# Reordering the software pipeline of the embed/attention/router couple loop: PE stage order with the matching DVE and ACT sequences

A Trainium2 kernel in raw Bass, reviewed for correctness before it was run.

## The reference

~~~python
import numpy as np
import jax
import jax.numpy as jnp
def _softmax(x, axis=-1):
    return jax.nn.softmax(x, axis=axis)
def _gelu(x):
    return jax.nn.gelu(x, approximate=True)
def _silu(x):
    return jax.nn.silu(x)
def _sigmoid(x):
    return jax.nn.sigmoid(x)
def _layernorm(x, axis=-1, eps=1e-05):
    m = jnp.mean(x, axis=axis, keepdims=True)
    v = jnp.var(x, axis=axis, keepdims=True)
    return (x - m) / jnp.sqrt(v + eps)
def _scatter_add(tgt, idx, src, axis=0):
    return tgt.at[idx].add(src)
def _segment_sum(src, seg, n):
    return jax.ops.segment_sum(src, seg, n)
kernel_name = 'mk_lm_tower_d1_tok_ids768_r4_1a2ed3'
def setup_inputs(seed: int=0):
    np.random.seed(seed)
    _w = jnp.asarray
    def _rec_inputs():
        import jax
        import jax.numpy as jnp
        _rk = jax.random.key(seed)
        x = jax.random.randint(jax.random.fold_in(_rk, 1), (16, 128), 0, 128, jnp.int32)
        mask_BS_i1_0 = jnp.where(jnp.ones((16, 128), dtype=bool), 1, 0).astype(jnp.int32)
        return (x, mask_BS_i1_0)
    x, mask_BS_i1_0 = _rec_inputs()
    def _L0_tok_setup():
        import jax, jax.numpy as jnp
        import numpy as np
        VOCAB = 8000
        D_MODEL = 192
        MAX_LEN = 128
        TYPE_VOCAB = 2
        PADDING_IDX = 1
        LN_EPS = 1e-12
        key = jax.random.key(seed)
        k1, k2, k3, k4, k5, k6 = jax.random.split(key, 6)
        B, S = (8, 1024)
        x = jax.random.randint(k1, (B, S), 0, MAX_LEN, dtype=jnp.int64)
        token_type_ids = jax.random.randint(k2, (B, S), 0, TYPE_VOCAB, dtype=jnp.int64)
        tok_table = jax.random.normal(k3, (VOCAB, D_MODEL), dtype=jnp.float32) * 0.02
        tok_table = tok_table.at[PADDING_IDX].set(0.0)
        pos_table = jax.random.normal(k4, (MAX_LEN, D_MODEL), dtype=jnp.float32) * 0.02
        type_table = jax.random.normal(k5, (TYPE_VOCAB, D_MODEL), dtype=jnp.float32) * 0.02
        gamma = jnp.ones((D_MODEL,), dtype=jnp.float32)
        beta = jnp.zeros((D_MODEL,), dtype=jnp.float32)
        return {'x': x, 'token_type_ids': token_type_ids, 'tok_table': tok_table, 'pos_table': pos_table, 'type_table': type_table, 'gamma': gamma, 'beta': beta}
    _L0_tok_all = _L0_tok_setup()
    _L0_tok_in = {k: v for k, v in _L0_tok_all.items() if k in ('tok_table', 'pos_table', 'type_table', 'gamma', 'beta')}
    del _L0_tok_all
    def _L0_attn_setup():
        import jax, jax.numpy as jnp
        import numpy as np
        import math
        B, L, DM = (4, 512, 192)
        H = 12
        FD = 16
        HD = DM // H
        EPS = 1e-12
        CHUNK = 128
        def taylor_exp(x):
            d = x.shape[-1]
            r2 = math.sqrt(2.0)
            rd = math.sqrt(float(d))
            rrd = math.sqrt(rd)
            x2 = (x[..., :, None] * x[..., None, :]).reshape(x.shape[:-1] + (d * d,)) / r2
            ones = jnp.ones(x.shape[:-1] + (1,), dtype=x.dtype)
            return jnp.concatenate([ones, x / rrd, x2 / rd], axis=-1)
        def linear_attn_causal(q, k, v, eps):
            b, h, l, D = q.shape
            e = v.shape[-1]
            n = l // CHUNK
            qc = q.reshape(b, h, n, CHUNK, D).transpose(2, 0, 1, 3, 4)
            kc = k.reshape(b, h, n, CHUNK, D).transpose(2, 0, 1, 3, 4)
            vc = v.reshape(b, h, n, CHUNK, e).transpose(2, 0, 1, 3, 4)
            mask = jnp.tril(jnp.ones((CHUNK, CHUNK), dtype=q.dtype))
            def step(carry, xs):
                S, s = carry
                qi, ki, vi = xs
                inner = jnp.einsum('bhcd,bhmd->bhcm', qi, ki) * mask
                num = jnp.einsum('bhcd,bhde->bhce', qi, S) + jnp.einsum('bhcm,bhme->bhce', inner, vi)
                den = jnp.einsum('bhcd,bhd->bhc', qi, s) + jnp.einsum('bhcd,bhcd->bhc', qi, jnp.cumsum(ki, axis=2))
                S = S + jnp.einsum('bhcd,bhce->bhde', ki, vi)
                s = s + ki.sum(axis=2)
                return ((S, s), num / (den + eps)[..., None])
            S0 = jnp.zeros((b, h, D, e), dtype=q.dtype)
            s0 = jnp.zeros((b, h, D), dtype=q.dtype)
            _, y = jax.lax.scan(step, (S0, s0), (qc, kc, vc))
            return y.transpose(1, 2, 0, 3, 4).reshape(b, h, l, e)
        key = jax.random.key(seed)
        k0, k1, k2, k3, k4 = jax.random.split(key, 5)
        hidden_states = jax.random.normal(k0, (B, L, DM), dtype=jnp.float32)
        scale = 1.0 / math.sqrt(DM)
        Wq = jax.random.normal(k1, (DM, H * FD), dtype=jnp.float32) * scale
        Wk = jax.random.normal(k2, (DM, H * FD), dtype=jnp.float32) * scale
        Wv = jax.random.normal(k3, (DM, H * HD), dtype=jnp.float32) * scale
        Wo = jax.random.normal(k4, (H * HD, DM), dtype=jnp.float32) * scale
        return {'hidden_states': hidden_states, 'Wq': Wq, 'Wk': Wk, 'Wv': Wv, 'Wo': Wo}
    _L0_attn_all = _L0_attn_setup()
    _L0_attn_in = {k: v for k, v in _L0_attn_all.items() if k in ('Wq', 'Wk', 'Wv', 'Wo')}
    del _L0_attn_all
    def _L0_ffn_setup():
        import jax, jax.numpy as jnp
        import numpy as np
        B, M, D = (32, 196, 192)
        N, P, H = (64, 1, 768)
        EPS = 1e-12
        def _l2norm(v, axis):
            n = jnp.sqrt(jnp.sum(v * v, axis=axis, keepdims=True))
            return v / jnp.maximum(n, EPS)
        key = jax.random.key(seed)
        ks = jax.random.split(key, 7)
        x = jax.random.normal(ks[0], (B, M, D), dtype=jnp.float32)
        phi = jax.random.normal(ks[1], (D, N, P), dtype=jnp.float32) * (1.0 / D ** 0.5)
        scale = jnp.ones((1,), dtype=jnp.float32)
        w1 = jax.random.normal(ks[2], (N, D, H), dtype=jnp.float32) * (1.0 / D ** 0.5)
        b1 = jnp.zeros((N, H), dtype=jnp.float32)
        w2 = jax.random.normal(ks[3], (N, H, D), dtype=jnp.float32) * (1.0 / H ** 0.5)
        b2 = jnp.zeros((N, D), dtype=jnp.float32)
        return {'x': x, 'phi': phi, 'scale': scale, 'w1': w1, 'b1': b1, 'w2': w2, 'b2': b2}
    _L0_ffn_all = _L0_ffn_setup()
    _L0_ffn_in = {k: v for k, v in _L0_ffn_all.items() if k in ('phi', 'scale', 'w1', 'b1', 'w2', 'b2')}
    del _L0_ffn_all
    return {'x': x, 'mask_BS_i1_0': mask_BS_i1_0, 'L0_tok_tok_table': _L0_tok_in['tok_table'], 'L0_tok_pos_table': _L0_tok_in['pos_table'], 'L0_tok_type_table': _L0_tok_in['type_table'], 'L0_tok_gamma': _L0_tok_in['gamma'], 'L0_tok_beta': _L0_tok_in['beta'], 'L0_attn_Wq': _L0_attn_in['Wq'], 'L0_attn_Wk': _L0_attn_in['Wk'], 'L0_attn_Wv': _L0_attn_in['Wv'], 'L0_attn_Wo': _L0_attn_in['Wo'], 'L0_ffn_phi': _L0_ffn_in['phi'], 'L0_ffn_scale': _L0_ffn_in['scale'], 'L0_ffn_w1': _L0_ffn_in['w1'], 'L0_ffn_b1': _L0_ffn_in['b1'], 'L0_ffn_w2': _L0_ffn_in['w2'], 'L0_ffn_b2': _L0_ffn_in['b2']}
def reference(x, mask_BS_i1_0, L0_tok_tok_table, L0_tok_pos_table, L0_tok_type_table, L0_tok_gamma, L0_tok_beta, L0_attn_Wq, L0_attn_Wk, L0_attn_Wv, L0_attn_Wo, L0_ffn_phi, L0_ffn_scale, L0_ffn_w1, L0_ffn_b1, L0_ffn_w2, L0_ffn_b2):
    import jax
    import jax.numpy as jnp
    def _L0_tok_ref(x, token_type_ids, tok_table, pos_table, type_table, gamma, beta):
        import jax, jax.numpy as jnp
        import numpy as np
        VOCAB = 8000
        D_MODEL = 192
        MAX_LEN = 128
        TYPE_VOCAB = 2
        PADDING_IDX = 1
        LN_EPS = 1e-12
        emb = tok_table[x] + pos_table[x] + type_table[token_type_ids]
        mean = jnp.mean(emb, axis=-1, keepdims=True)
        var = jnp.mean(jnp.square(emb - mean), axis=-1, keepdims=True)
        out = (emb - mean) * jax.lax.rsqrt(var + LN_EPS) * gamma + beta
        return out
    def _L0_attn_ref(hidden_states, Wq, Wk, Wv, Wo):
        import jax, jax.numpy as jnp
        import numpy as np
        import math
        B, L, DM = (4, 512, 192)
        H = 12
        FD = 16
        HD = DM // H
        EPS = 1e-12
        CHUNK = 128
        def taylor_exp(x):
            d = x.shape[-1]
            r2 = math.sqrt(2.0)
            rd = math.sqrt(float(d))
            rrd = math.sqrt(rd)
            x2 = (x[..., :, None] * x[..., None, :]).reshape(x.shape[:-1] + (d * d,)) / r2
            ones = jnp.ones(x.shape[:-1] + (1,), dtype=x.dtype)
            return jnp.concatenate([ones, x / rrd, x2 / rd], axis=-1)
        def linear_attn_causal(q, k, v, eps):
            b, h, l, D = q.shape
            e = v.shape[-1]
            n = l // CHUNK
            qc = q.reshape(b, h, n, CHUNK, D).transpose(2, 0, 1, 3, 4)
            kc = k.reshape(b, h, n, CHUNK, D).transpose(2, 0, 1, 3, 4)
            vc = v.reshape(b, h, n, CHUNK, e).transpose(2, 0, 1, 3, 4)
            mask = jnp.tril(jnp.ones((CHUNK, CHUNK), dtype=q.dtype))
            def step(carry, xs):
                S, s = carry
                qi, ki, vi = xs
                inner = jnp.einsum('bhcd,bhmd->bhcm', qi, ki) * mask
                num = jnp.einsum('bhcd,bhde->bhce', qi, S) + jnp.einsum('bhcm,bhme->bhce', inner, vi)
                den = jnp.einsum('bhcd,bhd->bhc', qi, s) + jnp.einsum('bhcd,bhcd->bhc', qi, jnp.cumsum(ki, axis=2))
                S = S + jnp.einsum('bhcd,bhce->bhde', ki, vi)
                s = s + ki.sum(axis=2)
                return ((S, s), num / (den + eps)[..., None])
            S0 = jnp.zeros((b, h, D, e), dtype=q.dtype)
            s0 = jnp.zeros((b, h, D), dtype=q.dtype)
            _, y = jax.lax.scan(step, (S0, s0), (qc, kc, vc))
            return y.transpose(1, 2, 0, 3, 4).reshape(b, h, l, e)
        b, l, _ = hidden_states.shape
        q = (hidden_states @ Wq).reshape(b, l, H, FD).transpose(0, 2, 1, 3)
        k = (hidden_states @ Wk).reshape(b, l, H, FD).transpose(0, 2, 1, 3)
        v = (hidden_states @ Wv).reshape(b, l, H, HD).transpose(0, 2, 1, 3)
        q = taylor_exp(q)
        k = taylor_exp(k)
        y = linear_attn_causal(q, k, v, EPS)
        y = y.transpose(0, 2, 1, 3).reshape(b, l, H * HD)
        return y @ Wo
    def _L0_ffn_ref(x, phi, scale, w1, b1, w2, b2):
        import jax, jax.numpy as jnp
        import numpy as np
        B, M, D = (32, 196, 192)
        N, P, H = (64, 1, 768)
        EPS = 1e-12
        def _l2norm(v, axis):
            n = jnp.sqrt(jnp.sum(v * v, axis=axis, keepdims=True))
            return v / jnp.maximum(n, EPS)
        xn = _l2norm(x, axis=2)
        phin = scale * _l2norm(phi, axis=0)
        logits = jnp.einsum('bmd,dnp->bmnp', xn, phin)
        d = jax.nn.softmax(logits, axis=1)
        b_, m_, n_, p_ = logits.shape
        c = jax.nn.softmax(logits.reshape(b_, m_, n_ * p_), axis=-1).reshape(b_, m_, n_, p_)
        xs = jnp.einsum('bmd,bmnp->bnpd', xn, d)
        h = jax.nn.gelu(jnp.einsum('bnpd,ndh->bnph', xs, w1) + b1[None, :, None, :], approximate=False)
        ys = jnp.einsum('bnph,nhd->bnpd', h, w2) + b2[None, :, None, :]
        y = jnp.einsum('bnpd,bmnp->bmd', ys, c)
        return y
    h = _L0_tok_ref(x, mask_BS_i1_0, L0_tok_tok_table, L0_tok_pos_table, L0_tok_type_table, L0_tok_gamma, L0_tok_beta)
    h = h + _L0_attn_ref(_layernorm(h, axis=-1), L0_attn_Wq, L0_attn_Wk, L0_attn_Wv, L0_attn_Wo)
    h = h + _L0_ffn_ref(_layernorm(h, axis=-1), L0_ffn_phi, L0_ffn_scale, L0_ffn_w1, L0_ffn_b1, L0_ffn_w2, L0_ffn_b2)
    return h
_drawn_inputs = setup_inputs
def setup_inputs(seed=0):
    import zlib
    import numpy as np
    out = dict(_drawn_inputs(seed))
    spreads = {'L0_tok_gamma': (1.0, 0.2),
     'L0_tok_beta': (0.0, 0.1),
     'L0_ffn_b1': (0.0, 0.8),
     'L0_ffn_b2': (0.0, 0.784)}
    factors = {'L0_ffn_phi': 8.0, 'L0_ffn_w1': 8.0, 'L0_ffn_w2': 8.0}
    for name, (base, spread) in spreads.items():
        noise = np.random.default_rng([zlib.crc32(name.encode()), seed]).standard_normal(out[name].shape)
        drawn = base * np.exp(spread * noise) if base else spread * noise
        out[name] = jnp.asarray(drawn.astype(out[name].dtype))
    for name, factor in factors.items():
        out[name] = (out[name] * factor).astype(out[name].dtype)
    return out
~~~

## The kernel before

This version passed the check below.

Parts that the change does not touch are left out, as marked.

~~~python
from contextlib import ExitStack
import concourse.bass as bass
from concourse import mybir
F32 = mybir.dt.float32
I32 = mybir.dt.int32
U32 = mybir.dt.uint32
ACT = mybir.ActivationFunctionType
ALU = mybir.AluOpType
AX = mybir.AxisListType
P = 128
B, S = 16, 128
D = 192
HD = D // 2
H, FD = 12, 16
HH = H // 2
NE, F = 64, 768
NC, J = 8, 2
NPAIR = NE // 2
G = 8
NG = NE // G
EARLY_NE = NE - 2 * G
GP = G // 2
KT1 = 2 * D // P
KT2 = F // P
SLOTS = 2 * GP
W1C = KT1 * F
W2C = 2 * KT2 * D
SLOT = W1C + W2C
LATE = 7620
TABLES = (8000, 128, 2)
MAGIC = float(0x5F3759DF)
PROJECT = ["XT'", "QK0'", "QK1'"]
ORDER = ["S0", "V", "S1", "PV0", "XT'", "YT0", "XN~", "PV1", "LT~", "YN0", "QK0'", "LN~", "WO0", "YT1", "DT~",
         "QK1'", "YN1", "XS~", "WO1", "CT~"]
def shared_uses(order):
    turns = [s for s in order if s[-1] in "'~V"]
    return {s: (n % 2, n // 2) for n, s in enumerate(turns)}, ((len(turns) + 1) // 2, len(turns) // 2)
def tower_kernel(nc, x, types, tok_table, pos_table, type_table, gamma, beta, wq, wk, wv, wo, phi, scale,
                 w1, b1, w2, b2, out):
    with ExitStack() as ctx:
        def sb(name, cols, parts=P):
            return ctx.enter_context(nc.sbuf_tensor(name, [parts, cols], F32))
        def sem(name):
            return ctx.enter_context(nc.semaphore(name))
        ring = sb("ring", SLOTS * SLOT)
        hidden = sb("hidden", B * D)[:, :].rearrange("p (b d) -> p b d", b=B)
        slots_t = sb("slots_t", KT1 * NPAIR * 32)[:, :].rearrange("p (k n c) -> p k n c", k=KT1, n=NPAIR)
        combine_t = sb("combine_t", B * S)[:, :].rearrange("p (b m) -> p b m", b=B)
        ident = sb("ident", P)[:, :]
        b1_t = sb("b1_t", KT2 * NE)[:, :].rearrange("p (t n) -> p t n", t=KT2)
        odd = sb("odd", 1)[:, :].bitcast(I32)
        late = sb("late", LATE)
        def carve(tensor, at, sizes):
            views = []
            for n in sizes:
                views.append(tensor[:, at:at + n])
                at += n
            return views, at
        (slot_out, h_sb, h_t, act_t, staged0, staged1, y_sb0, y_sb1), end = carve(
            late, 0, [B * D, F, F, F, KT1 * GP * 32, KT1 * GP * 32, D, D])
        assert end <= LATE
        slot_out = slot_out.rearrange("p (b d) -> p b d", b=B)
        h_sb = h_sb.rearrange("p (t c) -> p t c", t=KT2)
        h_t = h_t.rearrange("p (t e b) -> p t e b", t=KT2, e=G)
        act_t = act_t.rearrange("p (t r) -> p t r", t=KT2)
        staged = [s.rearrange("p (k n c) -> p k n c", k=KT1, n=GP) for s in (staged0, staged1)]
        y_sb = [y_sb0, y_sb1]
        (last_weights, batch_of_row), end = carve(late, end, [2 * S, B])
        assert end <= LATE
        last_weights = last_weights.rearrange("p (u m) -> p u m", u=2)
        def w1_slot(k):
# ... lines 72 to 77 left out
        EARLY_SLOT = 6
# ... lines 79 to 108 left out
        psum = ctx.enter_context(nc.psum_tensor("psum", [P, 8, 512], F32))
        PV_BANK, Y_BANK, WO_BANK, SHARED_BANK = 3, 4, 5, 6
# ... lines 111 to 136 left out
        shared_free = [sem(f"shared_free{i}") for i in range(2)]
        diag_low = sem("diag_low")
        diag_high = sem("diag_high")
        scores_done = sem("scores_done")
# ... lines 141 to 182 left out
        y_dram = nc.dram_tensor("slot_outputs", [EARLY_NE * B, D], F32, kind="Internal").ap()
        weights_dram = nc.dram_tensor("last_combine_weights", [2 * G, B, S], F32, kind="Internal").ap()
        def order_of(c):
            return PROJECT if c is None else [s for s in ORDER if runs(s, c)]
        def shared(stage, c):
            uses, _ = shared_uses(order_of(c))
# ... lines 189 to 211 left out
        def runs(stage, c):
            if "'" in stage:
                return runs_next(c)
            return runs_prev(c) if "~" in stage else runs_self(c)
        def wait_free(eng, stage, c):
            bank, before = shared(stage, c)
            eng.wait_ge(shared_free[bank], before + 1)
        def diagonal(eng, c, j, g, ready):
            b = c * J + j
            if j == 0:
# ... lines 222 to 224 left out
            eng.tensor_tensor(
                q_diag[0:HD, g], q_t[0:HD, g, j * S:(j + 1) * S].unsqueeze(1).to_broadcast([HD, HH, S]),
                head_mask[0:HD, :].unsqueeze(2).to_broadcast([HD, HH, S]), ALU.mult).then_inc(ready, 1)
        def first(i):
            return type(i) is int and i == 0
# ... lines 230 to 245 left out
        def _(sp):
# ... lines 247 to 272 left out
            load_w2(EARLY_SLOT, w2_pairs[EARLY_SLOT])
            wait_free(sp, "LT~", NC)
            load_w2(SLOTS - 1, w2_pairs[SLOTS - 1])
            wait_free(sp, "CT~", NC)
            sp.dma_start(weights_dram, combine_t[EARLY_NE:NE, :, :]).then_inc(weights_stored, 16)
            sp.wait_ge(weights_stored, 16)
# ... lines 279 to 281 left out
            with sp.Fori(1, NG // 2) as i:
                for u in range(2):
# ... lines 284 to 289 left out
                    for slot in range(GP * u, GP * (u + 1)):
                        k = slot - 3 if slot >= GP * u + 3 else slot + 1
                        sp.wait_ge((w2_loaded if slot >= GP * u + 3 else w1_loaded)[k], 16 * (i + 1))
                        load_w2(slot, w2_pairs[bass.ds(i * SLOTS + slot, 1)].squeeze(0))
            for c in range(NC):
# ... lines 295 to 299 left out
        def _(pool):
# ... lines 301 to 321 left out
            def gather(k):
                rows, landed = (emb_second, gathered_second) if type(k) is int and k == 1 else (emb, gathered)
                if type(k) is not int or k > 1:
                    pool.wait_ge(emb_summed, 1 if type(k) is int and k == 2 else k)
                if type(k) is int:
                    index = id_all[:, :, k * J:(k + 1) * J]
                else:
                    index = id_couple
                    pool.tensor_copy(id_couple, id_all[:, :, bass.ds(k * J, J)]).then_inc(ids_staged, 1)
# ... lines 331 to 338 left out
            def scale_shift(k):
                part = hidden[:, bass.ds(k * J, J), :]
                pool.wait_ge(emb_normed, k + 1)
                pool.tensor_tensor(part, part, gam.unsqueeze(1).to_broadcast([P, J, D]), ALU.mult)\
                    .then_inc(scaled, 1)
                pool.wait_ge(scaled, k + 1)
# ... lines 345 to 347 left out
            def body(c):
                if not runs_self(c):
                    return
                diagonal(pool, c, 1, 1, diag_high)
                if type(c) is not int or c < NC - 3:
                    gather(c + 3)
                if runs_embed(c):
                    scale_shift(c + 2)
                if runs_next(c):
                    diagonal(pool, c + 1, 0, 1, diag_high)
            gather(0)
            gather(1)
            scale_shift(0)
            gather(2)
            scale_shift(1)
            diagonal(pool, 0, 0, 1, diag_high)
            couples(pool, body, peeled=3)
            wait_free(pool, "XS~", NC)
            def stage(i, u):
                if not first(i):
# ... lines 368 to 372 left out
        def _(pe):
            pe.wait_ge(consts_ready, 7)
            def project(stage, c):
                bank, before = shared(stage, c)
                to = psum[:, SHARED_BANK + bank, :]
                if type(before) is not int or before > 0:
                    pe.wait_ge(shared_free[bank], before)
                if stage == "XT'":
                    pe.wait_ge(xa_ready, 1 if c is None else c + 2)
                    for half in range(2):
                        for j in range(J):
                            mm = turn(pe, to[0:HD, (half * J + j) * S:(half * J + j + 1) * S],
                                      xa[:, j, half * HD:(half + 1) * HD], P)
                elif stage[:2] == "QK":
                    wait_free(pe, "XT'", c)
                    for half in range(2):
                        at = int(stage[2]) * D + half * HD
                        for k in range(2):
                            mm = pe.matmul(to[0:HD, half * J * S:(half + 1) * J * S], w_qkv[0:HD, k, at:at + HD],
                                           xa_t[0:HD, k, :], start=(k == 0), stop=(k == 1))
                else:
                    for j in range(J):
                        for k in range(2):
# ... lines 396 to 398 left out
            def scores(c, j):
# ... lines 400 to 402 left out
                for m, (bank, g, h0, n) in enumerate([(0, 0, 0, 4), (1, 0, 4, 2), (1, 1, 0, 2), (2, 1, 2, 4)]):
                    pe.wait_ge((diag_low, diag_high)[g], b + 1)
                    if not first(b) and m != 2:
                        pe.wait_ge(squared, 3 * b + (bank - 2))
# ... lines 407 to 445 left out
            def route(stage, c):
                bank, before = shared(stage, c)
                to = psum[:, SHARED_BANK + bank, :]
                pe.wait_ge(shared_free[bank], before)
                if stage == "XN~":
                    pe.wait_ge(xn_ready, c)
                    for half in range(2):
                        for j in range(J):
                            mm = turn(pe, to[0:HD, (half * J + j) * S:(half * J + j + 1) * S],
                                      xn[:, j, half * HD:(half + 1) * HD], P)
                elif stage == "LT~":
                    wait_free(pe, "XN~", c)
                    for j in range(J):
                        for k in range(2):
                            mm = pe.matmul(to[NE * j:NE * (j + 1), 0:S], phi_n2[0:HD, k, :],
                                           xn_t[0:HD, k, j * S:(j + 1) * S], start=(k == 0), stop=(k == 1),
                                           skip_group_check=True)
                elif stage == "LN~":
                    wait_free(pe, "LT~", c)
                    mm = turn(pe, to[:, 0:P], log_t, P)
                elif stage == "DT~":
                    pe.wait_ge(disp_ready, c)
                    mm = turn(pe, to[:, 0:P], disp, P)
                elif stage == "XS~":
                    wait_free(pe, "DT~", c)
                    for j in range(J):
                        even, oddn = disp_t[:, j, 0:NE:2], disp_t[:, j, 1:NE:2]
                        for rows, tile, lo, hi, rhs in ((slice(0, P), 0, 0, P, even), (slice(0, P), 1, D - P, D, oddn),
                                                        (slice(0, NE), 2, P, D, even), (slice(NE, P), 2, 0, D - P, oddn)):
                            at = (tile * J + j) * NPAIR
                            mm = pe.matmul(to[rows, at:at + NPAIR], xn[:, j, lo:hi], rhs,
                                           start=True, stop=True, skip_group_check=True)
                else:
                    pe.wait_ge(comb_ready, c)
                    for j in range(J):
# ... lines 481 to 483 left out
            def body(c):
                for stage in ORDER:
                    if not runs(stage, c):
                        continue
                    if "'" in stage or stage == "V":
                        project(stage, c)
                    elif "~" in stage:
                        route(stage, c)
                    else:
                        attend[stage[:-1]](c, int(stage[-1]))
            pe.wait_ge(ids_fixed, 1)
# ... lines 495 to 527 left out
            def group(i, u):
# ... lines 529 to 550 left out
                for t in range(KT2):
                    if t in (0, 4):
                        pe.wait_ge(act_ready, 2 * g + (1 if t == 0 else 2))
                    for k in range(GP):
                        mm = pe.matmul(psum[32 * k:32 * k + 32, 4, 0:2 * D], act_t[:, t, 32 * k:32 * k + 32],
# ... lines 556 to 567 left out
        def _(dve):
            BEFORE, BODY = 81, 32
            base, done = [0], [0]
            def tick(ins):
                done[0] += 1
                ins.then_inc(vec_step, 1)
            def settle():
                dve.wait_ge(vec_step, base[0] + done[0])
            def step(ins):
                tick(ins)
                settle()
            def rsqrt(y, v, t, batch=None):
                step(dve.tensor_scalar(y.bitcast(I32), v.bitcast(I32), 1, None, ALU.logical_shift_right))
                step(dve.tensor_scalar(y.bitcast(I32), y.bitcast(I32), -1.0, MAGIC, ALU.mult, ALU.add))
                for k in range(3):
                    step(dve.scalar_tensor_tensor(out=t, in0=v, scalar=-0.5, in1=y, op0=ALU.mult, op1=ALU.mult))
                    tick(dve.tensor_tensor(t, t, y, ALU.mult))
                    if batch is not None:
                        mask_scores(batch[0], batch[1], k)
                    settle()
                    step(dve.scalar_tensor_tensor(out=y, in0=t, scalar=1.5, in1=y, op0=ALU.add, op1=ALU.mult))
            EMB, ATT, ROU = 0, J, 2 * J
            stats = small[:, 60:96].rearrange("p (j s) -> p j s", s=6)
            mv = small[:, 96:108].rearrange("p (j s) -> p j s", s=2)
            vs, rs, tmp = small[:, 108:116], small[:, 116:124], small[:, 124:132]
            max_d, den_d, rec_d = small[:, 132:133], small[:, 133:134], small[:, 134:135]
            max_c, den_c, rec_c = small[:, 136:138], small[:, 138:140], small[:, 140:142]
            den_y, rec_y = small[:, 142:154], small[:, 154:166]
            def statistics(e, a, r, here=None):
                def bn(at, rows):
                    for j in range(J):
                        ins = dve.bn_stats(stats[:, at + j, :], rows(j))
                    return ins
                def row(k):
                    return lambda j: hidden[:, bass.ds(k * J + j, 1), :]
                for k, done_rows in ((e, emb_normed), (a, xa_ready), (r, xn_ready)):
                    if k is not None and not first(k):
                        dve.wait_ge(done_rows, k)
                if e is not None:
                    if type(e) is int and e == 1:
                        rows3 = emb_second
                        dve.wait_ge(gathered_second, 16 * 3 * J)
                    else:
                        rows3 = emb
                        dve.wait_ge(gathered, 16 * 3 * J * (1 if first(e) else e))
                    tick(dve.tensor_tensor(emb_sum, rows3[:, 0], rows3[:, 1], ALU.add))
                if a is not None:
                    dve.wait_ge(hidden_ready, a + 1)
                    apart(dve)
                    ins = bn(ATT, row(a))
                if e is not None:
                    settle()
                    dve.tensor_tensor(emb_sum, emb_sum, rows3[:, 2], ALU.add).then_inc(emb_summed, 1)
                if here is not None:
                    diagonal(dve, here, 1, 0, diag_low)
                if r is not None:
                    dve.wait_ge(attended, J * (r + 1))
                    apart(dve)
                    ins = bn(ROU, row(r))
                if e is not None:
                    dve.wait_ge(emb_summed, e + 1)
                    apart(dve)
                    ins = bn(EMB, lambda j: emb_sum[:, j, :])
                step(ins)
                apart(dve)
                for at, k in ((ATT, a), (ROU, r), (EMB, e)):
                    if k is not None:
                        for j in range(J):
                            ins = dve.bn_aggr(mv[:, at + j, :], stats[:, at + j, :])
                step(ins)
                if e is not None:
                    tick(dve.tensor_scalar(vs[:, EMB:EMB + J], mv[:, EMB:EMB + J, 1], 1e-12, None, ALU.add))
                if a is not None:
                    tick(dve.tensor_scalar(vs[:, ATT:ATT + J], mv[:, ATT:ATT + J, 1], 1e-5, None, ALU.add))
                if r is not None:
                    tick(dve.tensor_scalar(vs[:, ROU:ROU + J], mv[:, ROU:ROU + J, 1], 1e-5, None, ALU.add))
                    tick(dve.tensor_scalar(vs[:, ROU + J:], mv[:, ROU:ROU + J, 1], float(D), None, ALU.mult))
                settle()
            def normalise(e, a, r, here=None):
                def centre(k, out, source, at, j):
                    return dve.tensor_scalar(out, source, mv[:, at + j, 0:1], rs[:, at + j:at + j + 1],
                                             ALU.subtract, ALU.mult)
                def attention_row(j):
                    if a is not None:
                        ins = centre(a, xa[:, j:j + 1, :], hidden[:, bass.ds(a * J + j, 1), :], ATT, j)
                        if j == J - 1:
                            ins.then_inc(xa_ready, 1)
                def embedded_row(j):
                    if e is not None:
                        ins = centre(e, hidden[:, bass.ds(e * J + j, 1), :], emb_sum[:, j:j + 1, :], EMB, j)
                        if j == J - 1:
                            ins.then_inc(emb_normed, 1)
                rsqrt(rs, vs, tmp, None if here is None else (here, 0))
                if r is None:
                    for row in (attention_row, embedded_row):
                        for j in range(J):
                            row(j)
                    return
                length, rstd_r, inverse = tmp[:, 0:J], rs[:, ROU:ROU + J], tmp[:, J:2 * J]
                tick(dve.tensor_tensor(length, vs[:, ROU + J:], rs[:, ROU + J:], ALU.mult))
                attention_row(0)
                settle()
                tick(dve.tensor_tensor(length, length, rstd_r, ALU.mult))
                attention_row(1)
                settle()
                tick(dve.tensor_scalar(length, length, 1e-12, None, ALU.max))
                embedded_row(0)
                settle()
                tick(dve.reciprocal(inverse, length))
                embedded_row(1)
                settle()
                step(dve.tensor_tensor(rstd_r, rstd_r, inverse, ALU.mult))
                for j in range(J):
                    ins = centre(r, xn[:, j:j + 1, :], hidden[:, bass.ds(r * J + j, 1), :], ROU, j)
                ins.then_inc(xn_ready, 1)
            def mask_scores(c, j, k):
                part = probs[:, j, 4 * k:4 * k + 4, :]
                dve.wait_ge(squared, 3 * (c * J + j) + (k + 1))
                dve.scalar_tensor_tensor(out=part, in0=part, scalar=1.0, in1=mask.unsqueeze(1).to_broadcast([P, 4, S]),
                                         op0=ALU.add, op1=ALU.mult).then_inc(masked, 1)
            heads = psum[:, Y_BANK, 0:3 * S].rearrange("p (h e) -> p h e", e=32)
            def invert_y(c, j):
                dve.wait_ge(y_turned, c * J + (j + 1))
                step(dve.tensor_scalar(den_y, heads[:, :, FD], 2e-12, None, ALU.add))
                tick(dve.reciprocal(rec_y, den_y))
            def normalise_y(c, j):
                settle()
                dve.tensor_tensor(yn.rearrange("p (h e) -> p h e", e=FD), heads[:, :, 0:FD],
                                  rec_y.unsqueeze(2).to_broadcast([P, H, FD]), ALU.mult).then_inc(y_normed, 1)
            def add_attention(c, j):
                b = c * J + j
                dve.wait_ge(wo_done, b + 1)
                row = hidden[:, bass.ds(b, 1), :]
                dve.tensor_tensor(row, row, psum[:, WO_BANK, 0:D].unsqueeze(1), ALU.add).then_inc(attended, 1)
            def dispatch_max(c):
                bank, before = shared("LT~", c)
                dve.wait_ge(shared_full[bank], before + 1)
                dve.tensor_reduce(max_d, psum[:, SHARED_BANK + bank, 0:S], AX.X, ALU.max, negate=True)\
                    .then_inc(max_d_ready, 1)
            def dispatch_norm(c):
                dve.wait_ge(exp_d_ready, c)
                step(dve.reciprocal(rec_d, den_d))
                dve.tensor_scalar(disp, exp_d, rec_d, None, ALU.mult).then_inc(disp_ready, 1)
            def combine_max(c):
                bank, before = shared("LN~", c)
                dve.wait_ge(shared_full[bank], before + 1)
                logits = psum[:, SHARED_BANK + bank, 0:P].rearrange("p (j n) -> p j n", j=J)
                step(dve.tensor_reduce(max_c, logits, AX.X, ALU.max))
                step(dve.tensor_tensor(log_c, logits, max_c.unsqueeze(2).to_broadcast([P, J, NE]), ALU.subtract))
                dve.sem_inc(shared_free[bank], 1)
                dve.sem_inc(log_c_ready, 1)
            def combine_norm(c):
                dve.wait_ge(exp_c_ready, c)
                step(dve.tensor_reduce(den_c, exp_c, AX.X, ALU.add))
                step(dve.reciprocal(rec_c, den_c))
                dve.tensor_tensor(comb, exp_c.unsqueeze(2).to_broadcast([P, J, 2, NE]),
                                  rec_c.unsqueeze(2).unsqueeze(3).to_broadcast([P, J, 2, NE]), ALU.mult)\
                    .then_inc(comb_ready, 1)
            def body(c):
                if type(c) is not int:
                    assert done[0] == BEFORE, done[0]
                    base[0], done[0] = c * BODY + (BEFORE - BODY), 0
                here, prev = runs_self(c), runs_prev(c)
                those = (c + 2 if runs_embed(c) else None, c + 1 if runs_next(c) else None, c - 1 if prev else None)
                if not runs_embed(c):
                    dve.wait_ge(emb_normed, NC)
                if not runs_next(c):
                    dve.wait_ge(xa_ready, NC)
                if first(c):
                    diagonal(dve, 0, 0, 0, diag_low)
                statistics(*those, c if here else None)
                normalise(*those, c if here else None)
                if here:
                    for k in range(3):
                        mask_scores(c, 1, k)
                    invert_y(c, 0)
                    normalise_y(c, 0)
                if prev:
                    dispatch_max(c)
                    dispatch_norm(c)
                    combine_max(c)
                if here:
                    add_attention(c, 0)
                    invert_y(c, 1)
                    normalise_y(c, 1)
                if runs_next(c):
                    diagonal(dve, c + 1, 0, 0, diag_low)
                if prev:
                    combine_norm(c)
                if here:
                    add_attention(c, 1)
                if type(c) is not int:
                    assert done[0] == BODY, done[0]
                    base[0], done[0] = BEFORE + (NC - 3) * BODY, 0
            dve.memset(vs, 1.0).then_inc(vec_step, 1)
            done[0] += 1
            dve.wait_ge(ids_loaded, 32)
            raw = ids.bitcast(I32)
            step(dve.tensor_copy(ids_f[0:B, 0, :], raw[0:B, 0:S]))
            step(dve.tensor_copy(ids_f[0:B, 2, :], raw[0:B, S:2 * S]))
            step(dve.tensor_copy(ids_f[0:B, 1, :], ids_f[0:B, 0, :]))
            for t, n in enumerate(TABLES):
                f = ids_f[0:B, t, :]
                step(dve.tensor_scalar(ids_w[0:B, :], f, 0.0, float(n), ALU.is_lt, ALU.mult))
                step(dve.tensor_tensor(f, f, ids_w[0:B, :], ALU.add))
                step(dve.tensor_scalar(f, f, 0.0, float(n - 1), ALU.max, ALU.min))
            dve.sem_inc(ids_fixed, 1)
            dve.wait_ge(ids_turned, 1)
            dve.tensor_copy(small[:, 0:3 * B].bitcast(U32), psum[:, Y_BANK, 0:3 * B]).then_inc(ids_ready, 1)
            dve.wait_ge(consts_ready, 7)
            step(dve.tensor_scalar(odd, odd, 4, 1, ALU.logical_shift_right, ALU.bitwise_and))
            dve.wait_ge(phi_loaded, 32)
            dve.tensor_tensor(phi_sq[0:HD], phi_sb[0:HD], phi_sb[0:HD], ALU.mult).then_inc(phi_squared, 1)
            dve.wait_ge(phi_summed, 1)
            n2, r, t = (phi_w[0:HD, i * NE:(i + 1) * NE] for i in range(3))
            step(dve.tensor_copy(n2, psum[0:HD, WO_BANK, 0:NE]))
            rsqrt(r, n2, t)
            step(dve.tensor_tensor(t, n2, r, ALU.mult))
            step(dve.tensor_scalar(t, t, 1e-12, None, ALU.max))
            step(dve.reciprocal(r, t))
            step(dve.tensor_scalar(r, r, phi_w[0:HD, 3 * NE:3 * NE + 1], None, ALU.mult))
            dve.tensor_tensor(phi_n2[0:HD], phi_sb[0:HD], r.unsqueeze(1).to_broadcast([HD, 2, NE]), ALU.mult)\
                .then_inc(phi_ready, 1)
            dve.wait_ge(b1_turned, 1)
            dve.tensor_copy(b1_t, psum[:, PV_BANK, 0:KT2 * NE].rearrange("p (t n) -> p t n", t=KT2))\
                .then_inc(b1_ready, 1)
# ... lines 794 to 798 left out
            def spread_last_weights():
                dve.wait_ge(weights_loaded, 16)
                step(dve.tensor_reduce(batch_of_row, ident.rearrange("p (e b) -> p b e", b=B), AX.X, ALU.add))
                for u in range(2):
                    dve.tensor_tensor(spread_weights[u], last_weights[:, u:u + 1, :].to_broadcast([P, B, S]),
                                      batch_of_row.unsqueeze(2).to_broadcast([P, B, S]), ALU.mult)\
                        .then_inc(weights_spread, 1)
            def add(c, bank, ready, done_adding):
# ... lines 807 to 810 left out
            def group(i, u):
# ... lines 812 to 828 left out
                dve.copy_predicated(y_sb[u], odd.to_broadcast([P, D]), psum[:, 4, D:2 * D]).then_inc(y_ready, 1)
            wait_free(dve, "CT~", NC)
            dve.memset(slot_out[NE // 2:NE], 0.0).then_inc(rows_zeroed, 1)
            groups(dve, group)
# ... lines 833 to 836 left out
        def _(act):
            def evacuate(stage, c):
                if c is not None and not runs(stage, c):
                    return
                bank, before = shared(stage, c)
                full = psum[:, SHARED_BANK + bank, :]
                act.wait_ge(shared_full[bank], before + 1)
                if stage == "XT'":
                    ins = act.copy(xa_t[0:HD], full[0:HD, :].rearrange("p (h m) -> p h m", h=2))
                elif stage[:2] == "QK":
                    n = int(stage[2])
                    act.copy((q_t, k_t)[n][0:HD], full[0:HD, :].rearrange("p (h m) -> p h m", h=2))\
                        .then_inc(qk_copied, 1)
                    act.wait_ge(qk_copied, n + 1 if c is None else 2 * (c + 1) + (n + 1))
                    act.sem_inc(shared_free[bank], 1)
                    return
                elif stage == "V":
                    ins = act.copy(v_aug[:, :, :, 0:FD], full[:, 0:J * D].rearrange("p (j h e) -> p j h e", j=J, e=FD))
                elif stage == "XN~":
                    ins = act.copy(xn_t[0:HD], full[0:HD, :].rearrange("p (h m) -> p h m", h=2))
                elif stage == "DT~":
                    ins = act.copy(disp_t, full[:, 0:P].rearrange("p (j n) -> p j n", j=J))
                elif stage == "XS~":
                    part = full[:, 0:3 * J * NPAIR].rearrange("p (t j n) -> p t n j", t=3, j=J)
                    even, oddn = bass.ds(c * J - J, J), bass.ds(c * J + (B - J), J)
# ... lines 862 to 864 left out
                    ins = act.copy(slots_t[NE:P, 1, :, oddn], part[NE:P, 2])
                else:
                    ins = act.copy(combine_t[:, bass.ds(c * J - J, J), :],
                                   full[:, 0:J * S].rearrange("p (j m) -> p j m", j=J))
                ins.then_inc(shared_free[bank], 1)
            def square(c, j):
                b = c * J + j
                for k, ready in enumerate((1, 3, 4)):
                    act.wait_ge(scores_done, 4 * b + ready)
                    act.activation(probs[:, j, 4 * k:4 * k + 4, :],
                                   psum[:, k, :].rearrange("p (h m) -> p h m", h=4), ACT.Square,
                                   bias=1.0, scale=0.25).then_inc(squared, 1)
            def copy_pv(c, j):
                act.wait_ge(pv_done, c * J + (j + 1))
                act.copy(pv_sb, psum[:, PV_BANK, 0:3 * S]).then_inc(pv_copied, 1)
            def copy_yn(c, j):
                act.wait_ge(yn_turned, c * J + (j + 1))
                act.copy(yn_t[0:HD], psum[0:HD, Y_BANK, 0:2 * S].rearrange("p (c m) -> p c m", c=2))\
                    .then_inc(yn_copied, 1)
            def dispatch_exp(c):
                if not runs_prev(c):
                    return
                bank, before = shared("LT~", c)
                logits = psum[:, SHARED_BANK + bank, 0:S]
                act.wait_ge(max_d_ready, c)
                act.activation(exp_d, logits, ACT.Exp, bias=max_d, accum_out=den_d).then_inc(exp_d_ready, 1)
                act.copy(log_t, logits).then_inc(shared_free[bank], 1)
            def combine_exp(c):
                if runs_prev(c):
                    act.wait_ge(log_c_ready, c)
                    act.activation(exp_c, log_c, ACT.Exp).then_inc(exp_c_ready, 1)
            def body(c):
                here = runs_self(c)
                if here:
                    square(c, 0)
                    evacuate("V", c)
                    if first(c):
                        act.wait_ge(emb_summed, 2)
                    square(c, 1)
                    copy_pv(c, 0)
                evacuate("XT'", c)
                evacuate("XN~", c)
                if here:
                    copy_pv(c, 1)
                dispatch_exp(c)
                if here:
                    copy_yn(c, 0)
                evacuate("QK0'", c)
                combine_exp(c)
                evacuate("DT~", c)
                evacuate("QK1'", c)
                if here:
                    copy_yn(c, 1)
                evacuate("XS~", c)
                evacuate("CT~", c)
            max_d, den_d = small[:, 132:133], small[:, 133:134]
            act.wait_ge(consts_ready, 7)
            for stage in PROJECT:
                evacuate(stage, None)
            couples(act, body)
            def group(i, u):
                g = 2 * i + u
                if is_group(i, u, NG - 2):
                    for k in range(2):
                        act.wait_ge(y_stored[k], 16 * (NG // 2 - 1))
                    act.wait_ge(rows_zeroed, 1)
                    act.dma_start(slot_out[0:EARLY_NE], y_dram.rearrange("(n b) d -> n b d", b=B))\
                        .then_inc(y_loaded, 16)
                act.wait_ge(w1_used, g + 1)
                act.copy(h_sb[:, :, 0:P // 2].rearrange("p t c -> p c t"),
                         psum[:, 0, 0:F // 2].rearrange("p (c t) -> p c t", t=KT2)).then_inc(h_copied, 1)
                for part, (t0, t1) in enumerate(((0, 4), (4, KT2))):
                    act.wait_ge(bias_added, 2 * g + (part + 1))
                    act.activation(act_t[:, t0:t1, :], h_t[:, t0:t1].rearrange("p t e b -> p t (e b)"), ACT.Gelu)\
                        .then_inc(act_ready, 1)
                act.wait_ge(w2_used, g + 1)
                if not first(i):
                    act.wait_ge(y_stored[u], 16 * i)
                act.copy(y_sb[u], psum[:, 4, 0:D]).then_inc(y_low, 1)
                if is_group(i, u, NG - 2) or is_group(i, u, NG - 1):
                    return
                act.wait_ge(y_ready, g + 1)
                act.dma_start(y_dram[bass.ds(g * P, P), :], y_sb[u]).then_inc(y_stored[u], 16)
            groups(act, group)
_INS = ['x', 'mask_BS_i1_0', 'L0_tok_tok_table', 'L0_tok_pos_table', 'L0_tok_type_table', 'L0_tok_gamma',
        'L0_tok_beta', 'L0_attn_Wq', 'L0_attn_Wk', 'L0_attn_Wv', 'L0_attn_Wo', 'L0_ffn_phi', 'L0_ffn_scale',
        'L0_ffn_w1', 'L0_ffn_b1', 'L0_ffn_w2', 'L0_ffn_b2']
_OUT = ((16, 128, 192), 'float32')
def kernel(**inputs):
    import numpy as _np
    import concourse.bacc as _bacc
# ... lines 956 to 959 left out
    for name in _INS:
        a = _np.ascontiguousarray(inputs[name])
        arrays[f"in_{name}_dram"] = a
        args.append(nc.dram_tensor(f"in_{name}_dram", a.shape, _mybir.dt.from_np(a.dtype), kind="ExternalInput").ap())
    shape, dtype = _OUT
    args.append(nc.dram_tensor("out_0_dram", shape, _mybir.dt.from_np(_np.dtype(dtype)), kind="ExternalOutput").ap())
# ... lines 966 to 969 left out
~~~

## The change

The loop over couples interleaves next-couple projection, this couple's attention and the previous couple's routing. The change runs the attention chain earlier. PE does YT0 and PV1 straight after PV0, DVE masks batch 0 inside `statistics` and batch 1 inside the rsqrt, and the first y normalisation moves ahead of the router normalisation. The routing stages LT~, LN~, DT~ and XS~ move later so that they fill gaps while attention results are in flight. ACT's evacuations are reordered to match the new PE order, and the shared-bank turns follow from `ORDER` automatically.

~~~diff
--- before.py
+++ after.py
@@ -29,10 +29,10 @@
 LATE = 7620
 TABLES = (8000, 128, 2)
 MAGIC = float(0x5F3759DF)
 PROJECT = ["XT'", "QK0'", "QK1'"]
-ORDER = ["S0", "V", "S1", "PV0", "XT'", "YT0", "XN~", "PV1", "LT~", "YN0", "QK0'", "LN~", "WO0", "YT1", "DT~",
-         "QK1'", "YN1", "XS~", "WO1", "CT~"]
+ORDER = ["S0", "V", "S1", "PV0", "YT0", "PV1", "XT'", "YN0", "XN~", "QK0'", "WO0", "YT1", "LT~", "QK1'", "YN1",
+         "LN~", "DT~", "WO1", "XS~", "CT~"]
 def shared_uses(order):
     turns = [s for s in order if s[-1] in "'~V"]
     return {s: (n % 2, n // 2) for n, s in enumerate(turns)}, ((len(turns) + 1) // 2, len(turns) // 2)
 def tower_kernel(nc, x, types, tok_table, pos_table, type_table, gamma, beta, wq, wk, wv, wo, phi, scale,
@@ -614,13 +614,16 @@
                 if a is not None:
                     dve.wait_ge(hidden_ready, a + 1)
                     apart(dve)
                     ins = bn(ATT, row(a))
+                if here is not None:
+                    diagonal(dve, here, 1, 0, diag_low)
                 if e is not None:
                     settle()
                     dve.tensor_tensor(emb_sum, emb_sum, rows3[:, 2], ALU.add).then_inc(emb_summed, 1)
                 if here is not None:
-                    diagonal(dve, here, 1, 0, diag_low)
+                    for k in range(3):
+                        mask_scores(here, 0, k)
                 if r is not None:
                     dve.wait_ge(attended, J * (r + 1))
                     apart(dve)
                     ins = bn(ROU, row(r))
@@ -656,27 +659,31 @@
                     if e is not None:
                         ins = centre(e, hidden[:, bass.ds(e * J + j, 1), :], emb_sum[:, j:j + 1, :], EMB, j)
                         if j == J - 1:
                             ins.then_inc(emb_normed, 1)
-                rsqrt(rs, vs, tmp, None if here is None else (here, 0))
+                rsqrt(rs, vs, tmp, None if here is None else (here, 1))
                 if r is None:
                     for row in (attention_row, embedded_row):
                         for j in range(J):
                             row(j)
+                    if here is not None:
+                        invert_y(here, 0)
+                        normalise_y(here, 0)
                     return
+                for j in range(J):
+                    attention_row(j)
+                if here is not None:
+                    invert_y(here, 0)
+                    normalise_y(here, 0)
                 length, rstd_r, inverse = tmp[:, 0:J], rs[:, ROU:ROU + J], tmp[:, J:2 * J]
-                tick(dve.tensor_tensor(length, vs[:, ROU + J:], rs[:, ROU + J:], ALU.mult))
-                attention_row(0)
-                settle()
+                step(dve.tensor_tensor(length, vs[:, ROU + J:], rs[:, ROU + J:], ALU.mult))
                 tick(dve.tensor_tensor(length, length, rstd_r, ALU.mult))
-                attention_row(1)
+                embedded_row(0)
                 settle()
                 tick(dve.tensor_scalar(length, length, 1e-12, None, ALU.max))
-                embedded_row(0)
-                settle()
-                tick(dve.reciprocal(inverse, length))
                 embedded_row(1)
                 settle()
+                step(dve.reciprocal(inverse, length))
                 step(dve.tensor_tensor(rstd_r, rstd_r, inverse, ALU.mult))
                 for j in range(J):
                     ins = centre(r, xn[:, j:j + 1, :], hidden[:, bass.ds(r * J + j, 1), :], ROU, j)
                 ins.then_inc(xn_ready, 1)
@@ -737,23 +744,18 @@
                     diagonal(dve, 0, 0, 0, diag_low)
                 statistics(*those, c if here else None)
                 normalise(*those, c if here else None)
                 if here:
-                    for k in range(3):
-                        mask_scores(c, 1, k)
-                    invert_y(c, 0)
-                    normalise_y(c, 0)
-                if prev:
-                    dispatch_max(c)
-                    dispatch_norm(c)
-                    combine_max(c)
-                if here:
                     add_attention(c, 0)
                     invert_y(c, 1)
                     normalise_y(c, 1)
+                if prev:
+                    dispatch_max(c)
                 if runs_next(c):
                     diagonal(dve, c + 1, 0, 0, diag_low)
                 if prev:
+                    dispatch_norm(c)
+                    combine_max(c)
                     combine_norm(c)
                 if here:
                     add_attention(c, 1)
                 if type(c) is not int:
@@ -901,21 +903,20 @@
                     if first(c):
                         act.wait_ge(emb_summed, 2)
                     square(c, 1)
                     copy_pv(c, 0)
+                    copy_pv(c, 1)
                 evacuate("XT'", c)
-                evacuate("XN~", c)
-                if here:
-                    copy_pv(c, 1)
-                dispatch_exp(c)
                 if here:
                     copy_yn(c, 0)
+                evacuate("XN~", c)
                 evacuate("QK0'", c)
-                combine_exp(c)
-                evacuate("DT~", c)
+                dispatch_exp(c)
                 evacuate("QK1'", c)
                 if here:
                     copy_yn(c, 1)
+                combine_exp(c)
+                evacuate("DT~", c)
                 evacuate("XS~", c)
                 evacuate("CT~", c)
             max_d, den_d = small[:, 132:133], small[:, 133:134]
             act.wait_ge(consts_ready, 7)
~~~

## The check

The check is the build for the chip, then a run in the instruction-level simulator with its race detector on. The run must end, and the outputs must be finite and agree with the reference within bounds. The ways it can end:

A. it passes
B. a data race: two accesses to the same memory (SBUF, PSUM or DRAM) that nothing orders, a PSUM bank conflict among them
C. a semaphore race: a wait that different increments can meet, or an increment or clear that is not ordered with a wait and can change what the wait sees
D. deadlock or hang: instructions wait on each other for ever, whether the build finds the cycle, the simulator stops, or the run times out
E. NaN or inf turns up in an output or on the way
F. wrong values: finite, but they differ from the reference by more than the check allows
G. a read of memory that was never written or still holds another tile's data, or an access out of bounds
H. the build refuses the kernel: no space, an operand or instruction that the hardware rules do not allow, or a check of the builder such as low-precision accumulation
I. the chip stops the program with an error

## The review, before the run

**Shared PSUM banks.** In a full couple the new turns are V0, XT'1, XN~0, QK0'1, LT~0, QK1'1, LN~0, DT~1, XS~0, CT~1. Each bank still gets five uses per trip.
- Couple 0 keeps V, XT', QK0', QK1'. Couple 7 keeps V, XN~, LT~, LN~, DT~, XS~, CT~. Couple 8 keeps its six. The relative order is unchanged there, so the `wait_free(..., NC)` users see the same counts.
- LN~ is freed by DVE and the other stages by ACT. PE waits for each free before the next use, so the increments stay ordered.

**Deadlock, full couple.**
- DVE's `diagonal(here, 1, 0, ...)` needs only S0. The masks for batch 0 need `square(c, 0)`. The masks for batch 1 need S1, whose diagonals are already issued.
- PV1 and `copy_pv(c, 1)` follow. XT' needs `xa_ready`, which comes straight after the rsqrt. YN0 needs `normalise_y(here, 0)`, which needs YT0.
- LT~ feeds `dispatch_max`, then ACT's exp, then QK1' evacuation. The next diagonal needs nothing later than that.
- LN~ follows YN1, whose `y_normed` is already given. `combine_exp` then waits only on `combine_max`. No cycle was found, and couples 0, 7 and 8 also close.

**DVE tick counts.** `statistics` gives 7, the rsqrt 11, the length chain still 5, two `invert_y` 4, dispatch 1, combine 2+2. The total is 32 = `BODY`. Couple 0 is also unchanged, so 81 holds.

**Single buffers found safe.**
- `pv_sb`: YT0 precedes PV1 on PE, and `copy_pv(c, 1)` waits for PV1.
- `yn`, `yn_t`: YT1 follows YN0, and YN1 follows WO0.
- `q_t`, `k_t`: `square(c, 1)` waits for S1 before ACT rewrites them.
- `log_t`, `exp_d`, `exp_c`, `disp`, `disp_t`, `comb`: each rewrite follows a wait that implies the last reader finished.
- `xa`: the batch 0 masks wait for S0 of this couple, which follows the previous XT'.

**`xn`, the least trusted place.** It has one copy, indexed only by `j`. DVE writes it at the end of `normalise` (`centre(r, xn[:, j:j + 1, :], ...)`). PE reads it in XN~ and again in XS~ (`pe.matmul(to[rows, at:at + NPAIR], xn[:, j, lo:hi], rhs, ...)`). No semaphore is dedicated to "XS~ has finished with `xn`".

For c = 1..7 the protection is indirect. `mask_scores(here, 0, k)` waits on `squared`, which needs S0(c), and PE issues S0(c) after XS~(c-1).

Couple 8 (`NC`) has no `here`, so there are no masks. Before writing `xn`, DVE waits on `emb_normed`, `xa_ready`, `xn_ready`, `attended` and `vec_step`, all of which DVE increments itself. `apart` is not shown, but nothing suggests that it waits on PE.

The last PE event DVE has observed is therefore `dve.wait_ge(wo_done, b + 1)` in `add_attention(7, 1)`, which is WO1(7).
- Old order: `"YN1", "XS~", "WO1", "CT~"`. WO1(7) implies that XS~(7) had read `xn`.
- New order: `"DT~", "WO1", "XS~", "CT~"`. XS~(7) comes after WO1(7), so `wo_done` = 16 says nothing about it.

XS~(7) also waits for ACT's DT~ evacuation. DVE's last ACT wait, `exp_c_ready`, comes from `combine_exp`, which now precedes that evacuation. So no chain leads from XS~(7)'s reads to DVE's couple 8 write of `xn`.

In time, XS~(7) probably finishes first, because DVE still has bn_stats and about twenty dependent steps to run. Values would then come out right, but the accesses are unordered and a race detector should report a write after read.

**Numerics.** The arithmetic is unchanged; only its position moved.

Chances: A 22, B 66, C 3, D 4, E 1, F 2, G 1, H 1, I 0.

Forecast: B.

## The result

The version failed with a data race.

~~~text
RaceCondition: Single-core race (core 0)
WRITE(late) without proper synchronization with prior op READ(late) which is PE instruction #638, but this WRITE is only synchronized with PE instructions through #637.
Prior Instruction I-1014 :  PE Matmult wait:S[shared_free0]>=37 out=[dt.float32@psum_set+3584:[[4096, 128], [1, 32]]] in=[dt.float32@late_set+4032:[[7620, 128], [2, 32]], dt.float32@late_set+2688:[[7620, 128], [1, 128]]] start_tensor_calc=True stop_tensor_calc=True tile_size=(128, 128) tile_position=(0, 0) 
Current Instruction I-2343 : DVE TensorScalarPtr wait:S[vec_step]>=320 out=[dt.float32@late_set+2688:[[7620, 128], [1, 192]]] in=[dt.float32@hidden_set+2688:[[3072, 128], [1, 192]], dt.float32@late_set+7086:[[7620, 128], [1, 1]], dt.float32@late_set+7102:[[7620, 128], [1, 1]]] op0=AluOpType.subtract reverse0=False op1=AluOpType.mult reverse1=False apply_transpose=False is_tensor_scalar_addr=False is_scalar_tensor_tensor=False is_tensor_tensor_scan=False negate_second_output=False 
~~~

## The repair

A later version passed the same check. Against the failing version:

~~~diff
--- before.py
+++ after.py
@@ -737,18 +737,20 @@
                 here, prev = runs_self(c), runs_prev(c)
                 those = (c + 2 if runs_embed(c) else None, c + 1 if runs_next(c) else None, c - 1 if prev else None)
                 if not runs_embed(c):
                     dve.wait_ge(emb_normed, NC)
                 if not runs_next(c):
                     dve.wait_ge(xa_ready, NC)
                 if first(c):
                     diagonal(dve, 0, 0, 0, diag_low)
                 statistics(*those, c if here else None)
+                if not here:
+                    wait_free(dve, "XS~", NC - 1)
                 normalise(*those, c if here else None)
                 if here:
                     add_attention(c, 0)
                     invert_y(c, 1)
                     normalise_y(c, 1)
                 if prev:
                     dispatch_max(c)
                 if runs_next(c):
                     diagonal(dve, c + 1, 0, 0, diag_low)
~~~

## Why

The fault is in the new tail of `ORDER`: `"LN~", "DT~", "WO1", "XS~", "CT~"`. The old tail ended `"XS~", "WO1", "CT~"`. `xn` has one copy. PE reads it in XS~, and DVE rewrites it at the end of `normalise` with `centre(r, xn[:, j:j + 1, :], ...)`.

**The prior instruction is XS~ of couple 7.**
- It reads 128 columns at late+2688 and 32 columns of stride 2, which fits `xn[:, j, lo:hi]` with `disp_t[:, j, 0:NE:2]`. Its wait is `shared_free0` >= 37.
- Couple 7 has the turns V, XN~, LT~, LN~, DT~, XS~, CT~. DT~ is therefore on bank 0 with two uses before it in that couple.
- Earlier bank 0 uses are 2 from `PROJECT`, 2 from couple 0 and 5 in each of couples 1 to 6, which makes 34.
- `before` is 36, so `wait_free(pe, "DT~", c)` waits for 37.

**The current instruction is the first `xn` write of couple 8.**
- It reads hidden+2688, which is 14 * 192. Batch 14 is row 0 of `r` = 7, so c = 8.
- Its wait agrees. `vec_step` is 241 after the loop over couples 1 to 5, then couple 6 adds 30 and couple 7 adds 29, which gives 300.
- Couple 8 adds 4 in `statistics`, 11 in `rsqrt` and 5 in the length chain, which gives 320.

**What orders the two.** In couples 1 to 7, `mask_scores(here, 0, k)` waits on `squared`, which needs S0 of that couple. PE issues S0 after the previous couple's XS~. Couple 8 has no `here`, hence no masks.

The last PE event that DVE has waited for is then `dve.wait_ge(wo_done, b + 1)` in `add_attention(7, 1)`. Under the old order WO1(7) came after XS~(7), so this wait covered XS~'s reads. Under the new order WO1(7) comes first.

The tool says that the write is ordered only through PE #637, one short of the XS~ matmul #638. That fits #637 being the end of WO1(7), although the attention code that would show it is left out.

**The repair.** `if not here: wait_free(dve, "XS~", NC - 1)` stands before `normalise`.
- XS~(7) is on bank 1. Earlier uses are 1 + 2 + 30, and XN~ and LN~ of couple 7 add 2. `before` is 35 and the wait is for 36.
- ACT gives that increment with its last XS~ copy, after `act.wait_ge(shared_full[bank], before + 1)`. The line that raises `shared_full` is left out, but the run that passed confirms the chain.
- In couple 8 DVE now rewrites `xn` only after XS~(7) has been computed and evacuated. This is a cure: a real wait from the reader to the writer.
- It closes no cycle, because everything XS~(7) needs from DVE was issued in couple 7.

The shown repair changes nothing else. The new mask places, the moved y normalisation and the ACT order all remain in the version that passed, so they are not the fault. Restoring XS~ before WO1 should also restore the order (not run).

The evidence does not show whether the simulator's values were wrong: the tool reported missing order, not a bad result.

## On a chip

Nothing on a chip would hold DVE back either: the Trainium skill's "Trainium Architecture — The Big Picture" calls the engines independent processors and unsynchronised access to shared memory a real hazard. If XS~(7) ran late, its matmuls would read couple 7's normalised rows in place of couple 6's and give wrong expert inputs with no error. No run shows whether the timing ever allows this, and DVE has about twenty dependent steps before the write.

## The review in hindsight

The review was right, down to the buffer, the couple and the pair of stages. The deciding step was to take a buffer without its own release semaphore, `xn`, and ask which wait covers XS~'s reads in each couple, the last included: "Couple 8 (`NC`) has no `here`, so there are no masks." It then compared the two orders of XS~ and WO1 against `wo_done`, and the message fits that chain exactly.

One phrase could mislead. The review says that DVE's last ACT wait comes from `combine_exp`, "which now precedes that evacuation". In the old `body` of ACT, `combine_exp(c)` already stood before `evacuate("DT~", c)`, so this part did not change. The conclusion stands, because the swap of XS~ and WO1 alone removed the order.

## What to carry to other kernels

When stages of an in-order engine are reordered, list every buffer whose reuse is protected only by a later event of that engine, and check that the event still comes after the last read. Do this separately for the peeled first and last trips: here the masks ordered couples 1 to 7, and the drain trip, which runs no masks, lost its only cover. A buffer with one copy and two reading stages needs a wait that follows the later stage, such as the release of that stage's own PSUM bank.
